# Projection, output, router and FFN products run on fp32 operands in place of split fp16 pairs, with the split tiles, their semaphores and the Pool work removed

A Trainium2 kernel in raw Bass, reviewed for correctness before it was run.

## The reference

~~~python
import numpy as np
import jax
import jax.numpy as jnp
def _softmax(x, axis=-1):
    return jax.nn.softmax(x, axis=axis)
def _gelu(x):
    return jax.nn.gelu(x, approximate=True)
def _silu(x):
    return jax.nn.silu(x)
def _sigmoid(x):
    return jax.nn.sigmoid(x)
def _layernorm(x, axis=-1, eps=1e-05):
    m = jnp.mean(x, axis=axis, keepdims=True)
    v = jnp.var(x, axis=axis, keepdims=True)
    return (x - m) / jnp.sqrt(v + eps)
def _scatter_add(tgt, idx, src, axis=0):
    return tgt.at[idx].add(src)
def _segment_sum(src, seg, n):
    return jax.ops.segment_sum(src, seg, n)
kernel_name = 'mk_sandwich_d1_jaxref_r4_c14b80'
def setup_inputs(seed: int=0):
    np.random.seed(seed)
    _w = jnp.asarray
    def _L0_attn_setup():
        import jax, jax.numpy as jnp
        import numpy as np
        D_MODEL = 256
        N_HEADS = 16
        HEAD_DIM = D_MODEL // N_HEADS
        MAX_LEN = 512
        BATCH = 2
        SEQ = 512
        key = jax.random.key(seed)
        ks = jax.random.split(key, 10)
        s = 1.0 / np.sqrt(D_MODEL)
        inp = {'x': jax.random.normal(ks[0], (BATCH, SEQ, D_MODEL), dtype=jnp.float32), 'Wq': jax.random.uniform(ks[1], (D_MODEL, D_MODEL), jnp.float32, -s, s), 'bq': jax.random.uniform(ks[2], (D_MODEL,), jnp.float32, -s, s), 'Wk': jax.random.uniform(ks[3], (D_MODEL, D_MODEL), jnp.float32, -s, s), 'bk': jax.random.uniform(ks[4], (D_MODEL,), jnp.float32, -s, s), 'Wv': jax.random.uniform(ks[5], (D_MODEL, D_MODEL), jnp.float32, -s, s), 'bv': jax.random.uniform(ks[6], (D_MODEL,), jnp.float32, -s, s), 'Wo': jax.random.uniform(ks[7], (D_MODEL, D_MODEL), jnp.float32, -s, s), 'bo': jax.random.uniform(ks[8], (D_MODEL,), jnp.float32, -s, s), 'rel_emb': jax.random.normal(ks[9], (MAX_LEN * 2 - 1, HEAD_DIM), dtype=jnp.float32)}
        return inp
    _L0_attn_in = _L0_attn_setup()
    def _L0_ffn_setup():
        import jax, jax.numpy as jnp
        import numpy as np
        B, S, D = (8, 1024, 256)
        E, R, K = (6, 16, 2)
        key = jax.random.key(seed)
        ks = jax.random.split(key, 9)
        sc = 0.02
        return {'x': jax.random.normal(ks[0], (B, S, D), jnp.float32), 'base_W': jax.random.normal(ks[1], (D, D), jnp.float32) * sc, 'base_b': jax.random.normal(ks[2], (D,), jnp.float32) * sc, 'shared_A': jax.random.normal(ks[3], (R, D), jnp.float32) * sc, 'shared_B': jax.random.normal(ks[4], (D, R), jnp.float32) * sc, 'routed_A': jax.random.normal(ks[5], (E, R, D), jnp.float32) * sc, 'routed_B': jax.random.normal(ks[6], (E, D, R), jnp.float32) * sc, 'router_W': jax.random.normal(ks[7], (E, D), jnp.float32) * sc, 'router_b': jax.random.normal(ks[8], (E,), jnp.float32) * sc}
    _L0_ffn_in = _L0_ffn_setup()
    _d = {'L0_attn_x': _L0_attn_in['x'], 'L0_attn_Wq': _L0_attn_in['Wq'], 'L0_attn_bq': _L0_attn_in['bq'], 'L0_attn_Wk': _L0_attn_in['Wk'], 'L0_attn_bk': _L0_attn_in['bk'], 'L0_attn_Wv': _L0_attn_in['Wv'], 'L0_attn_bv': _L0_attn_in['bv'], 'L0_attn_Wo': _L0_attn_in['Wo'], 'L0_attn_bo': _L0_attn_in['bo'], 'L0_attn_rel_emb': _L0_attn_in['rel_emb'], 'L0_ffn_base_W': _L0_ffn_in['base_W'], 'L0_ffn_base_b': _L0_ffn_in['base_b'], 'L0_ffn_shared_A': _L0_ffn_in['shared_A'], 'L0_ffn_shared_B': _L0_ffn_in['shared_B'], 'L0_ffn_routed_A': _L0_ffn_in['routed_A'], 'L0_ffn_routed_B': _L0_ffn_in['routed_B'], 'L0_ffn_router_W': _L0_ffn_in['router_W'], 'L0_ffn_router_b': _L0_ffn_in['router_b']}
    _x0 = _d['L0_attn_x']
    _d['L0_attn_x'] = jax.random.normal(jax.random.fold_in(jax.random.key(seed), 1), (16, 1024, 256), dtype=_x0.dtype)
    del _x0
    return _d
def reference(L0_attn_x, L0_attn_Wq, L0_attn_bq, L0_attn_Wk, L0_attn_bk, L0_attn_Wv, L0_attn_bv, L0_attn_Wo, L0_attn_bo, L0_attn_rel_emb, L0_ffn_base_W, L0_ffn_base_b, L0_ffn_shared_A, L0_ffn_shared_B, L0_ffn_routed_A, L0_ffn_routed_B, L0_ffn_router_W, L0_ffn_router_b):
    def _L0_attn_ref(x, Wq, bq, Wk, bk, Wv, bv, Wo, bo, rel_emb):
        import jax, jax.numpy as jnp
        import numpy as np
        D_MODEL = 256
        N_HEADS = 16
        HEAD_DIM = D_MODEL // N_HEADS
        MAX_LEN = 512
        BATCH = 2
        SEQ = 512
        B, L, _ = x.shape
        def lin(x, W, b):
            return jnp.einsum('bld,ed->ble', x, W) + b
        def split_heads(t):
            return t.reshape(B, L, N_HEADS, HEAD_DIM).transpose(0, 2, 1, 3)
        q = split_heads(lin(x, Wq, bq))
        k = split_heads(lin(x, Wk, bk))
        v = split_heads(lin(x, Wv, bv))
        r = jnp.arange(L)
        idx = r[None, :] - r[:, None] + (MAX_LEN - 1)
        rel = rel_emb[idx]
        qk = jnp.einsum('bhld,bhrd->bhlr', q, k) / np.sqrt(HEAD_DIM)
        qk = qk + jnp.einsum('bhld,lrd->bhlr', q, rel)
        att = jax.nn.softmax(qk, axis=-1)
        out = jnp.einsum('bhlr,bhrd->bhld', att, v)
        out = out.transpose(0, 2, 1, 3).reshape(B, L, D_MODEL)
        return lin(out, Wo, bo)
    def _L0_ffn_ref(x, base_W, base_b, shared_A, shared_B, routed_A, routed_B, router_W, router_b):
        import jax, jax.numpy as jnp
        import numpy as np
        B, S, D = (8, 1024, 256)
        E, R, K = (6, 16, 2)
        base_out = jax.lax.stop_gradient(jnp.einsum('bsi,oi->bso', x, base_W) + base_b)
        shared_out = jnp.einsum('bsr,or->bso', jnp.einsum('bsi,ri->bsr', x, shared_A), shared_B)
        logits = jnp.einsum('bsi,ei->bse', x, router_W) + router_b
        gate = jax.nn.softmax(logits, axis=-1)
        topk_w, topk_i = jax.lax.top_k(gate, K)
        sparse_w = jnp.sum(jax.nn.one_hot(topk_i, E, dtype=gate.dtype) * topk_w[..., None], axis=-2)
        sparse_w = sparse_w / (jnp.sum(sparse_w, axis=-1, keepdims=True) + 1e-06)
        h = jnp.einsum('bsi,eri->bser', x, routed_A)
        routed_outs = jnp.einsum('bser,eor->bseo', h, routed_B)
        routed_out = jnp.einsum('bseo,bse->bso', routed_outs, sparse_w)
        return base_out + shared_out + routed_out
    x = L0_attn_x
    x = x + _layernorm(_L0_attn_ref(_layernorm(x, axis=-1), L0_attn_Wq, L0_attn_bq, L0_attn_Wk, L0_attn_bk, L0_attn_Wv, L0_attn_bv, L0_attn_Wo, L0_attn_bo, L0_attn_rel_emb), axis=-1)
    x = x + _layernorm(_L0_ffn_ref(_layernorm(x, axis=-1), L0_ffn_base_W, L0_ffn_base_b, L0_ffn_shared_A, L0_ffn_shared_B, L0_ffn_routed_A, L0_ffn_routed_B, L0_ffn_router_W, L0_ffn_router_b), axis=-1)
    return x
_drawn_inputs = setup_inputs
def setup_inputs(seed=0):
    import zlib
    import numpy as np
    out = dict(_drawn_inputs(seed))
    spreads = {}
    factors = {}
    for name, (base, spread) in spreads.items():
        noise = np.random.default_rng([zlib.crc32(name.encode()), seed]).standard_normal(out[name].shape)
        drawn = base * np.exp(spread * noise) if base else spread * noise
        out[name] = jnp.asarray(drawn.astype(out[name].dtype))
    for name, factor in factors.items():
        out[name] = (out[name] * factor).astype(out[name].dtype)
    return out
~~~

## The kernel before

This version passed the check below.

Parts that the change does not touch are left out, as marked.

~~~python
from contextlib import ExitStack
import numpy as np
import concourse.bass as bass
from concourse import mybir
B, L, D = 16, 1024, 256
H, HD = 16, 16
MAX_LEN = 512
NREL = 2 * MAX_LEN - 1
E, R = 6, 16
P = 128
NT = B * L // P
TPB = L // P
JC = L // P
NJP = JC // 2
IW = 32
NI = P // IW
NG = NJP * NI
ROWS = 96
SPLIT = (0, 0, 1)
SPLIT_ST = (0, 1, 0)
TWC = 3 * P
NU = 2 * L
NA = R + E * R
NH = NA + E
EPS = 1e-5
NBUF = 3
def buffer(t, g):
    return (t * NG + g) % NBUF
def sandwich_kernel(nc, x, wqT, bq, wkT, bk, wvT, bv, woT, bo, relT, baseT, base_b,
                    shAT, shBT, roAT, roBT, rtT, rtb, out):
    f32, f16 = mybir.dt.float32, mybir.dt.float16
    ALU = mybir.AluOpType
    ACT = mybir.ActivationFunctionType
    AX = mybir.AxisListType
    qk_s = nc.dram_tensor("qk_s", (2, 2, B + 1, D, L), f16, kind="Internal").ap()
    v_s = nc.dram_tensor("v_s", ((B + 1) * TPB, P, H * 32), f32, kind="Internal").ap()
    t_s = nc.dram_tensor("t_s", (2, HD, NU + 1), f16, kind="Internal").ap()
    tw_s = nc.dram_tensor("tw_s", (ROWS, NU), f16, kind="Internal").ap()
    ctx = ExitStack()
    with ctx:
        def sb(name, shape, dt=f32):
            return ctx.enter_context(nc.sbuf_tensor(name, shape, dt))
        def sem(name):
            return ctx.enter_context(nc.semaphore(name))
# ... lines 45 to 49 left out
        mask_r = sb("mask_r", [ROWS, H, IW], f16)
        tri = sb("tri", [P, E, E])
        mhalf = sb("mhalf", [P, 1])
        eps = sb("eps", [P, 1])
        one = sb("one", [P, 1])
        w_q = sb("w_q", [P, 2, D])
        w_k = sb("w_k", [P, 2, D])
        w_v = sb("w_v", [P, 2, D])
        w_o = sb("w_o", [P, 2, D])
        w_base = sb("w_base", [P, 2, D])
        w_a = sb("w_a", [P, 2, NH])
        w_b = sb("w_b", [NA, D])
        w_q2 = sb("w_q2", [P, 2, 2, D], f16)
        w_k2 = sb("w_k2", [P, 2, 2, D], f16)
        w_v2 = sb("w_v2", [P, 2, 2, D], f16)
        w_o2 = sb("w_o2", [P, 2, 2, D], f16)
        w_base2 = sb("w_base2", [P, 2, 2, D], f16)
        w_a2 = sb("w_a2", [P, 2, 2, NH], f16)
        w_b2 = sb("w_b2", [NA, 2, D], f16)
        b_qk = sb("b_qk", [P, 4])
        b_v = sb("b_v", [P, D])
        b_o = sb("b_o", [P, D])
        b_base = sb("b_base", [P, D])
        b_rt = sb("b_rt", [P, E])
        relf = sb("relf", [HD, NREL])
        tf = sb("tf", [HD, NU + 1])
        th = sb("th", [HD, NU + 1], f16)
        tl = sb("tl", [HD, NU + 1], f16)
        tw = sb("tw", [ROWS, NJP, TWC], f16)
        ks = sb("ks", [ROWS, H // 2, L], f16)
        vs = sb("vs", [P, JC, H, 32])
# ... lines 81 to 87 left out
        nmm = sb("nmm", [P, H, IW], f16)
        ot = sb("ot", [P, 4, P])
        parts = sb("parts", [P, NJP, H, 17])
        nmt = sb("nmt", [P, NJP, H])
        nmin = sb("nmin", [P, H])
        dm = sb("dm", [P, NJP, H])
        wst = sb("wst", [P, NJP, H])
        wp = sb("wp", [P, NJP, H, 17])
        osum = sb("osum", [P, H, 17])
        rden = sb("rden", [P, H])
        o = sb("o", [P, H, HD])
        oT = sb("oT", [P, 2, P])
        oT2 = sb("oT2", [P, 2, 2, P], f16)
        xin = sb("xin", [P, D])
        xn = sb("xn", [P, D])
        xT = sb("xT", [P, 2, P])
        xT2 = sb("xT2", [P, 2, 2, P], f16)
        st0 = sb("st0", [P, 6])
        mv0 = sb("mv0", [P, 2])
        ve0 = sb("ve0", [P, 1])
        rs0 = sb("rs0", [P, 1])
        qkf = sb("qkf", [P, 4, P])
        qkb = sb("qkb", [P, 4, P])
        qkh = sb("qkh", [P, 4, P], f16)
        qkl = sb("qkl", [P, 4, P], f16)
        vf = sb("vf", [P, D])
        vpad = sb("vpad", [P, H, 32])
        xr = sb("xr", [P, D])
        y0 = sb("y0", [P, D])
        y = sb("y", [P, D])
        yn = sb("yn", [P, D])
        x1 = sb("x1", [P, D])
        x1b = sb("x1b", [P, D])
        xn1 = sb("xn1", [P, D])
        x1T = sb("x1T", [P, 2, P])
        x1T2 = sb("x1T2", [P, 2, 2, P], f16)
        st1 = sb("st1", [P, 6])
        mv1 = sb("mv1", [P, 2])
        ve1 = sb("ve1", [P, 1])
        rs1 = sb("rs1", [P, 1])
        st2 = sb("st2", [P, 6])
        mv2 = sb("mv2", [P, 2])
        ve2 = sb("ve2", [P, 1])
        rs2 = sb("rs2", [P, 1])
        st3 = sb("st3", [P, 6])
        mv3 = sb("mv3", [P, 2])
        ve3 = sb("ve3", [P, 1])
        rs3 = sb("rs3", [P, 1])
        hf = sb("hf", [P, NH])
        lg = sb("lg", [P, E])
        nlm = sb("nlm", [P, 1])
# ... lines 139 to 142 left out
        cgt = sb("cgt", [P, E, E])
        ceq = sb("ceq", [P, E, E])
        ceqt = sb("ceqt", [P, E, E])
        cadd = sb("cadd", [P, E, E])
        rank = sb("rank", [P, E])
        sw = sb("sw", [P, E])
        ssum = sb("ssum", [P, 1])
        ssume = sb("ssume", [P, 1])
        rss = sb("rss", [P, 1])
        swn = sb("swn", [P, E])
        hw = sb("hw", [P, NA])
        hT = sb("hT", [NA, P])
        hT2 = sb("hT2", [NA, 2, P], f16)
        osum2 = sb("osum2", [P, 2, H, 17])
        y20 = sb("y20", [P, D])
        y2 = sb("y2", [P, D])
        y2n = sb("y2n", [P, D])
        res = sb("res", [P, D])
        sc = ctx.enter_context(nc.psum_tensor("sc", [P, 6, 512], f32))
        pw = ctx.enter_context(nc.psum_tensor("pw", [P, 512], f32))
        pm = ctx.enter_context(nc.psum_tensor("pm", [P, 512], f32))
        p_max = pm[0:H, 0:P]
        p_n = pm[:, P:2 * P]
        p_t = pm[:, 2 * P:4 * P]
        s_const = sem("s_const")
        s_cpool = sem("s_cpool")
        s_cdve = sem("s_cdve")
        s_tsplit = sem("s_tsplit")
        s_tst = sem("s_tst")
# ... lines 172 to 192 left out
        s_oTp = sem("s_oTp")
        s_oT = sem("s_oT")
        s_wo = sem("s_wo")
        s_y0 = sem("s_y0")
        s_nmtp = sem("s_nmtp")
# ... lines 198 to 205 left out
        s_x1Tp = sem("s_x1Tp")
        s_x1T = sem("s_x1T")
        s_x1b = sem("s_x1b")
        s_hp = sem("s_hp")
        s_hf = sem("s_hf")
        s_lg = sem("s_lg")
        s_eg = sem("s_eg")
        s_hw = sem("s_hw")
        s_hTp = sem("s_hTp")
        s_hT = sem("s_hT")
        s_y2p = sem("s_y2p")
        s_y20 = sem("s_y20")
# ... lines 218 to 224 left out
        s_xn = sem("s_xn")
        s_xTp = sem("s_xTp")
        s_xT = sem("s_xT")
        s_qkp = sem("s_qkp")
        s_qkf = sem("s_qkf")
        s_qks = sem("s_qks")
        s_qkst = sem("s_qkst")
        s_vp = sem("s_vp")
        s_vf = sem("s_vf")
        s_v = sem("s_v")
        s_vst = sem("s_vst")
        s_nmr = sem("s_nmr")
        s_oT2 = sem("s_oT2")
        s_xT2 = sem("s_xT2")
        s_x1T2 = sem("s_x1T2")
        s_hT2 = sem("s_hT2")
        s_y = sem("s_y")
        s_yn = sem("s_yn")
        s_y2 = sem("s_y2")
        s_y2n = sem("s_y2n")
        s_step = sem("s_step")
        N_CONST = 20 * 16
        block = ctx.enter_context(nc.Block())
        def batch_of(t):
            return t // TPB
        assert (NT - 2) % NBUF == 0
        def passes(eng, tile):
            tile(-TPB, 0, att=False, proj=True, a=False, b=False)
# ... lines 253 to 256 left out
            with nc.Fori(2, NT, NBUF, engines=(eng.engine,), hint_back_edge=True) as t:
                for k in range(NBUF):
                    tile(t + k, t + (k + TPB), att=True, proj=True, a=True, b=True, ph=(2 + k) % NBUF)
            tile(NT, None, att=False, proj=False, a=True, b=True, ph=NT % NBUF)
            tile(NT + 1, None, att=False, proj=False, a=False, b=True)
        @block.sync
        def _(sp):
            def const(dst, src):
                sp.dma_start(dst, src).then_inc(s_const, 16)
            def two(a):
                return a.rearrange("(c p) n -> p c n", p=P)
            sp.sem_inc(s_out, 16)
            const(relf[:, :], relT)
            for dst, src in ((w_q, wqT), (w_k, wkT), (w_v, wvT), (w_o, woT), (w_base, baseT)):
                const(dst[:, :, :], two(src))
            const(w_a[:, :, 0:R], two(shAT))
            const(w_a[:, :, R:NA], two(roAT))
            const(w_a[:, :, NA:NH], two(rtT))
            const(w_b[0:R, :], shBT)
            const(w_b[R:NA, :], roBT)
            for c in range(2):
                const(b_qk[:, c:c + 1], bq[c * P:(c + 1) * P].rearrange("(p a) -> p a", a=1))
                const(b_qk[:, 2 + c:3 + c], bk[c * P:(c + 1) * P].rearrange("(p a) -> p a", a=1))
            for dst, src in ((b_v, bv), (b_o, bo), (b_base, base_b), (b_rt, rtb)):
                const(dst[:, :], src.rearrange("(a n) -> a n", a=1).to_broadcast((P, src.shape[0])))
            const(xin[:, :], x[0:P, :])
            assert N_CONST == 16 * 20
# ... lines 284 to 289 left out
            for s in range(2):
                for k, part in enumerate(SPLIT_ST):
                    r = (3 * s + k) * HD
                    sp.dma_start(tw_s[r:r + HD, :], t_s[part, :, 1 - s:1 - s + NU]).then_inc(s_tws, 16)
            sp.wait_ge(s_tws, 6 * 16)
            def load_window(it, jp):
# ... lines 296 to 318 left out
            def after(sem, value):
                sp.wait_ge(sem, value)
                sp.sem_inc(s_step, 1)
            def tile(b, it, att, proj, a, bb, new=False, last=False, end=False, wrap=False, first=False):
                t = b * TPB + it
                n = t + TPB
# ... lines 325 to 380 left out
                if proj:
                    after(s_v, n + 1)
                    dst = v_s[n] if isinstance(n, int) else v_s[bass.ds(n, 1)].rearrange("a p f -> (a p) f")
                    sp.dma_start(dst, vpad[:, :, :].rearrange("p h d -> p (h d)")).then_inc(s_vst, 16)
                if last and not end:
                    after(s_pv, t * NJP + 3)
# ... lines 387 to 428 left out
        def _(pool):
# ... lines 430 to 441 left out
            g.memset(nmm[:, :, :], 0.0)
            pool.drain()
            def keep(v, op, base, pattern, mult):
                g.affine_select(out=v, in_=v, compare_op=op, fill=0.0, base=base, pattern=pattern,
                                channel_multiplier=mult)
            keep(ident[:, :], ALU.is_equal, 0, [[-1, P]], 1)
            keep(ident16[:, :], ALU.is_equal, 0, [[-1, H]], 1)
# ... lines 449 to 457 left out
            keep(tri[:, :, :], ALU.is_gt, 0, [[1, E], [-1, E]], 0)
            pool.drain().then_inc(s_cpool, 1)
            def mask(i):
                src = raw[:, :, i * IW:(i + 1) * IW]
                g.tensor_tensor(qm[:, i, :, :], src, mask_q[:, :, :], ALU.mult)
                g.tensor_tensor(rm[:, i, :, :, :].rearrange("p i h s -> p h i s"),
                                src.rearrange("p h (i s) -> p h i s", s=2),
                                mask_r[:, :, :].rearrange("p h (i s) -> p h i s", s=2),
                                ALU.mult).then_inc(s_mask, 1)
            def rstd(dst, mv, ve):
                g.tensor_tensor(ve[:, :], mv[:, 1:2], eps[:, :], ALU.add)
                pool.drain()
                return g.tensor_tensor(dst[:, :], ve[:, :], mhalf[:, :], ALU.pow)
            def split(two, whole, inc):
                g.tensor_tensor(two[0], whole, ones_like(whole), ALU.mult)
                pool.drain()
                g.tensor_tensor(two[1], whole, two[0], ALU.subtract).then_inc(inc, 1)
            def ones_like(x):
                return one[0:x.shape[0], :].to_broadcast(tuple(x.shape))
            def flat(x):
                return x.rearrange("p c i -> p (c i)")
            def tile(t, n, att, proj, a, b, ph=None):
                if att:
                    if isinstance(t, int) and t == 0:
                        pool.wait_ge(s_raw, 96)
                        for i in range(NI - 1):
                            mask(i)
                    pool.wait_ge(s_scores, t * NG)
                    mask(NI - 1)
                if b:
                    pool.wait_ge(s_x1T, t - 1)
                    split([flat(x1T2[:, k, :, :]) for k in range(2)], flat(x1T[:, :, :]), s_x1T2)
                    g.tensor_copy(x1b[:, :], x1[:, :])
                if proj:
                    pool.wait_ge(s_xT, n + 1)
                    split([flat(xT2[:, k, :, :]) for k in range(2)], flat(xT[:, :, :]), s_xT2)
                    pool.wait_ge(s_mv0, n + 2)
                    rstd(rs0, mv0, ve0).then_inc(s_rs0, 1)
                if a:
                    pool.wait_ge(s_wst, t)
                    pool.wait_ge(s_part, t * NJP)
                    g.tensor_tensor(wp[:, :, :, :].rearrange("p j h d -> p (j h) d"),
                                    parts[:, :, :, :].rearrange("p j h d -> p (j h) d"),
                                    wst[:, :, :].rearrange("p j (h a) -> p (j h) a", a=1)
                                    .to_broadcast((P, NJP * H, 17)), ALU.mult).then_inc(s_wp, 1)
                    pool.drain()
                    wf = wp[:, :, :, :].rearrange("p j h d -> p (j h d)")
                    o2 = osum2[:, :, :, :].rearrange("p j h d -> p (j h d)")
                    n2 = 2 * H * 17
                    g.tensor_tensor(o2, wf[:, 0:n2], wf[:, n2:2 * n2], ALU.add)
                    pool.drain()
                    g.tensor_tensor(osum[:, :, :].rearrange("p h d -> p (h d)"), o2[:, 0:n2 // 2],
                                    o2[:, n2 // 2:n2], ALU.add).then_inc(s_osum, 1)
                if proj:
                    pool.wait_ge(s_qkf, n + 1)
                    g.tensor_tensor(qkb[:, :, :], qkf[:, :, :],
                                    b_qk[:, :].rearrange("p (e a) -> p e a", a=1).to_broadcast((P, 4, P)), ALU.add)
                    pool.drain()
                    pool.wait_ge(s_qkst, n * 64)
                    split([flat(qkh[:, :, :]), flat(qkl[:, :, :])], flat(qkb[:, :, :]), s_qks)
                if a:
                    pool.wait_ge(s_oT, t)
                    split([flat(oT2[:, k, :, :]) for k in range(2)], flat(oT[:, :, :]), s_oT2)
                if proj:
                    pool.wait_ge(s_vst, n * 16)
                    pool.wait_ge(s_vf, n + 1)
                    g.tensor_tensor(vpad[:, :, 0:HD], vf[:, :].rearrange("p (h d) -> p h d", d=HD),
                                    b_v[:, :].rearrange("p (h d) -> p h d", d=HD), ALU.add).then_inc(s_v, 1)
                if b:
                    pool.wait_ge(s_hT, t - 1)
                    split([hT2[:, 0, :], hT2[:, 1, :]], hT[:, :], s_hT2)
                if a:
                    pool.wait_ge(s_y0, t)
                    g.tensor_tensor(y[:, :], y0[:, :], b_o[:, :], ALU.add).then_inc(s_y, 1)
                if b:
                    pool.wait_ge(s_y20, t - 1)
                    g.tensor_tensor(y2[:, :], y20[:, :], b_base[:, :], ALU.add).then_inc(s_y2, 1)
                if a:
                    pool.wait_ge(s_mv1, t)
                    rstd(rs1, mv1, ve1).then_inc(s_rs1, 1)
                if b:
                    pool.wait_ge(s_mv3, t - 1)
                    rstd(rs3, mv3, ve3).then_inc(s_rs3, 1)
# ... lines 541 to 563 left out
        def _(pe):
            mm = nc.tensor.matmul
            pe.wait_ge(s_const, N_CONST)
            pe.wait_ge(s_cpool, 1)
            pe.wait_ge(s_cdve, 1)
            def scores(g, c, buf):
                jp, i = divmod(g, NI)
# ... lines 571 to 573 left out
                for h in range(H // 2):
                    last = mm(bank[:, 2 * h * IW:(2 * h + 2) * IW], ks[:, h, j:j + P],
                              qm[:, i, 2 * h:2 * h + 2, :].rearrange("p h i -> p (h i)"),
                              start=(h == 0), stop=False, skip_group_check=True)
                for k in range(IW // 2):
                    u = P - 1 - (i * IW + 2 * k) + c * P
                    last = mm(out3[:, :, 2 * k:2 * k + 2], tw[:, jp, u:u + P], rm[:, i, k, :, :],
                              start=False, stop=False, skip_group_check=True)
                return last
            def transpose_max(g_count):
                pe.wait_ge(s_rmax, g_count)
                nc.tensor.transpose(p_max, r2[:, :], ident[:, :]).then_inc(s_maxT, 1)
            def shift(buf, g_count):
                pe.wait_ge(s_nm, g_count)
                for c in range(2):
                    last = mm(sc[:, 2 * buf + c, :], ones16[:, :],
                              nmm[:, :, :].rearrange("p h i -> p (h i)"),
                              start=False, stop=True, skip_group_check=True)
                last.then_inc(s_shift, 1)
            def pv(jp, half):
                for col in (2 * half, 2 * half + 1):
                    for c in range(2):
                        for q in range(4):
                            h = 4 * col + q
                            last = mm(pw[32 * q:32 * q + 32, col * P:(col + 1) * P], vs[:, 2 * jp + c, h, :],
                                      prob[:, jp % 2, c, h, :], start=(c == 0), stop=(c == 1))
                return last
            def transpose_parts(stage):
                pe.wait_ge(s_ot, stage + 1)
                for col in range(4):
                    last = nc.tensor.transpose(pw[:, col * P:(col + 1) * P], ot[:, col, :], ident[:, :])
                last.then_inc(s_ott, 1)
            def transpose2(dst, src):
                for c in range(2):
                    last = nc.tensor.transpose(dst[:, c * P:(c + 1) * P], src[:, c * P:(c + 1) * P],
                                               ident[:, :])
                return last
            def product(dst, *pairs):
                steps = [(lhs(i), rhs(j)) for lhs, rhs in pairs for i, j in ((0, 0), (0, 1), (1, 0))]
                for m, (lhs, rhs) in enumerate(steps):
                    last = mm(dst, lhs, rhs, start=(m == 0), stop=(m == len(steps) - 1))
                return last
            def both(lhs, rhs, cols=slice(None)):
                return [(lambda i, c=c: lhs[:, i, c, cols], lambda j, c=c: rhs[:, j, c, :]) for c in range(2)]
            def mixed(t, g, att, a, b):
                jp, k = divmod(g, NI)
                if k == 1 and (a if jp == 0 else att):
                    mm(p_n[:, 0:H], nm[:, (jp - 1) % 2, :], ident16[:, :], start=True, stop=True)\
                        .then_inc(s_nmtp, 1)
                    return s_nmt, t * NJP + jp
                if g == 0 and b:
                    pe.wait_ge(s_xn1, t - 1)
                    transpose2(p_t, xn1).then_inc(s_x1Tp, 1)
                    return s_x1T, t - 1
                if g == 3 and b:
                    pe.wait_ge(s_x1T2, t - 1)
                    product(p_t[:, 0:NH], *both(x1T2, w_a2)).then_inc(s_hp, 1)
                    return s_hf, t - 1
                if g == 8 and a:
                    pe.wait_ge(s_o, t)
                    transpose2(p_t, o[:, :, :].rearrange("p h d -> p (h d)")).then_inc(s_oTp, 1)
                    return s_oT, t
                if g == 11 and a:
                    pe.wait_ge(s_oT2, t)
                    product(p_t, *both(oT2, w_o2)).then_inc(s_wo, 1)
                    return s_y0, t
                if g == 10 and b:
                    pe.wait_ge(s_hw, t - 1)
                    nc.tensor.transpose(p_n[0:NA, :], hw[:, :], ident[:, :]).then_inc(s_hTp, 1)
                    return s_hT, t - 1
                if g == 12 and b:
                    pe.wait_ge(s_hT2, t - 1)
                    product(p_t, *both(x1T2, w_base2), (lambda i: hT2[:, i, :], lambda j: w_b2[:, j, :]))\
                        .then_inc(s_y2p, 1)
                    return s_y20, t - 1
                return None
            def wide(t, n, g, att, proj, a):
                jp, k = divmod(g, NI)
                if k and (a if jp == 0 else att):
                    pj = (jp - 1) % NJP
                    if k == 1:
                        pe.wait_ge(s_exp, t * NG + g - 1)
                        pe.wait_ge(s_vs[pj], batch_of(t - 1 if jp == 0 else t) * 16 + 16)
                        if proj and jp < 3:
                            pe.wait_ge((s_xT, s_qkf, s_vf)[jp], n + 1)
                        else:
                            pe.wait_ge(s_part, t * NJP + jp - 1)
                        pv(pj, 0)
                    elif k == 2:
                        pv(pj, 1).then_inc(s_pv, 1)
                    else:
                        transpose_parts(t * NJP + jp - 1)
                if k == 0 and jp < 3 and proj:
                    if a if jp == 0 else att:
                        pe.wait_ge(s_part, t * NJP + jp - 1)
                    elif jp == 0:
                        pe.wait_ge(s_vf, n)
                    if jp == 0:
                        pe.wait_ge(s_xn, n + 1)
                        transpose2(pw[:, 0:2 * P], xn).then_inc(s_xTp, 1)
                    elif jp == 1:
                        pe.wait_ge(s_xT2, n + 1)
                        for m, w in enumerate((w_q2, w_k2)):
                            for e in range(2):
                                last = product(pw[:, (2 * m + e) * P:(2 * m + e + 1) * P],
                                               *both(w, xT2, slice(e * P, (e + 1) * P)))
                        last.then_inc(s_qkp, 1)
                    else:
                        pe.wait_ge(s_qkf, n + 1)
                        product(pw[:, 0:D], *both(xT2, w_v2)).then_inc(s_vp, 1)
            def tile(t, n, att, proj, a, b, ph=None):
                read = None
                for g in range(NG):
                    jp, k = divmod(g, NI)
                    old = a if g == 0 else att
                    if att:
                        if k == 0:
                            pe.wait_ge(s_tw[jp], t * 16 + 16)
                            pe.wait_ge(s_ks[jp], batch_of(t) * 96 + 96)
                        if jp == 0:
                            pe.wait_ge(s_mask, t * NI + k + 1)
                        free = t * NG + g - NBUF + 1
                        if not (isinstance(free, int) and free <= 0):
                            pe.wait_ge(s_exp, free)
                        scores(g, 0, buffer(ph, g))
                    if read is not None:
                        pe.wait_ge(*read)
                    if old:
                        transpose_max(t * NG + g)
# ... lines 703 to 707 left out
                    if old:
                        pe.wait_ge(s_nmr, t * NG + g)
                    read = mixed(t, g, att, a, b)
                    if not wide_first:
                        wide(t, n, g, att, proj, a)
                    if old:
                        shift(buffer(ph, g - 1), t * NG + g)
            passes(pe, tile)
        @block.scalar
        def _(act):
            A = nc.scalar.activation
            act.wait_ge(s_const, N_CONST)
            act.wait_ge(s_cdve, 1)
            def copy(dst, src):
                return A(dst, src, ACT.Copy)
            def exp(g, buf, count, free):
                jp, i = divmod(g, NI)
# ... lines 725 to 730 left out
            def before(g, t, ph):
                pg = (g - 1) % NG
                exp(pg, buffer(ph, g - 1), t * NG + g, (t - 1 if g == 0 else t) * NJP + pg // NI - 1)
            def tile(t, n, att, proj, a, b, ph=None):
                for g in range(NG):
                    jp, k = divmod(g, NI)
# ... lines 737 to 744 left out
                    if g == 0 and b:
                        act.wait_ge(s_x1Tp, t - 1)
                        copy(x1T[:, :, :].rearrange("p c i -> p (c i)"), p_t).then_inc(s_x1T, 1)
                    if g == 3 and b:
                        act.wait_ge(s_hp, t - 1)
                        copy(hf[:, :], p_t[:, 0:NH]).then_inc(s_hf, 1)
                    if g == 10 and b:
                        act.wait_ge(s_hTp, t - 1)
                        copy(hT[:, :], p_n[0:NA, :]).then_inc(s_hT, 1)
                    if g == 11 and a:
                        act.wait_ge(s_wo, t)
                        copy(y0[:, :], p_t).then_inc(s_y0, 1)
                    if g == 12 and b:
                        act.wait_ge(s_y2p, t - 1)
                        copy(y20[:, :], p_t).then_inc(s_y20, 1)
                    if g == 2 and a:
                        act.wait_ge(s_dm, t)
# ... lines 762 to 765 left out
                    if k == 2 and old:
                        act.wait_ge(s_pv, stage + 1)
                        copy(ot[:, :, :].rearrange("p c i -> p (c i)"), pw[:, :]).then_inc(s_ot, 1)
                    if k == 3 and old:
                        act.wait_ge(s_ott, stage + 1)
                        if jp == 1 and a:
                            act.wait_ge(s_wp, t)
                        copy(parts[:, pj, :, :],
                             pw[:, :].rearrange("p (h d) -> p h d", d=32)[:, :, 0:17]).then_inc(s_part, 1)
                    if g == 0 and proj:
                        act.wait_ge(s_xTp, n + 1)
                        copy(xT[:, :, :].rearrange("p c i -> p (c i)"), pw[:, 0:2 * P]).then_inc(s_xT, 1)
                    if g == 4 and proj:
                        act.wait_ge(s_qkp, n + 1)
                        act.wait_ge(s_qks, n)
                        copy(qkf[:, :, :].rearrange("p e i -> p (e i)"), pw[:, :]).then_inc(s_qkf, 1)
                    if g == 8 and proj:
                        act.wait_ge(s_vp, n + 1)
                        act.wait_ge(s_v, n)
                        copy(vf[:, :], pw[:, 0:D]).then_inc(s_vf, 1)
                    if g == 8 and a:
                        act.wait_ge(s_oTp, t)
                        copy(oT[:, :, :].rearrange("p c i -> p (c i)"), p_t).then_inc(s_oT, 1)
                    if a if g == 0 else att:
                        before(g, t, ph)
            passes(act, tile)
        @block.vector
        def _(dve):
            v = nc.vector
            def stats(st, mv, src):
                v.bn_stats(st[:, :], src)
                dve.drain()
                return v.bn_aggr(mv[:, :], st[:, :])
            def normal(dst, src, mv, rs):
                return v.tensor_scalar(dst, src, mv[:, 0:1], rs[:, 0:1], ALU.subtract, ALU.mult)
            dve.wait_ge(s_const, N_CONST)
            stats(st0, mv0, xin[:, :]).then_inc(s_mv0, 1)
            v.tensor_scalar(w_k[:, :, :], w_k[:, :, :], HD ** -0.5, None, ALU.mult)
            v.tensor_scalar(b_qk[:, 2:4], b_qk[:, 2:4], HD ** -0.5, None, ALU.mult)
            dve.drain()
            weights = ((w_q, w_q2), (w_k, w_k2), (w_v, w_v2), (w_o, w_o2), (w_base, w_base2), (w_a, w_a2))
            for w, w2 in weights:
                v.tensor_copy(w2[:, 0, :, :], w[:, :, :])
            v.tensor_copy(w_b2[:, 0, :], w_b[:, :])
            dve.drain()
            for w, w2 in weights:
                v.tensor_tensor(w2[:, 1, :, :], w[:, :, :], w2[:, 0, :, :], ALU.subtract)
            v.tensor_tensor(w_b2[:, 1, :], w_b[:, :], w_b2[:, 0, :], ALU.subtract).then_inc(s_cdve, 1)
            dve.wait_ge(s_rs0, 1)
            normal(xn[:, :], xin[:, :], mv0, rs0).then_inc(s_xn, 1)
            v.memset(tf[:, 0:1], 0.0)
            v.tensor_copy(tf[:, 1:1 + MAX_LEN], relf[:, NREL - MAX_LEN:NREL])
            v.tensor_copy(tf[:, 1 + MAX_LEN:1 + MAX_LEN + NREL], relf[:, :])
            v.tensor_copy(tf[:, 1 + MAX_LEN + NREL:NU + 1],
                          relf[:, NREL - 1:NREL].to_broadcast((HD, NU - MAX_LEN - NREL)))
            dve.drain()
            v.tensor_copy(th[:, :], tf[:, :]).then_inc(s_tsplit, 1)
            dve.drain()
            v.tensor_tensor(tl[:, :], tf[:, :], th[:, :], ALU.subtract).then_inc(s_tsplit, 1)
            dve.wait_ge(s_cpool, 1)
            def maxima(buf, count):
                dve.wait_ge(s_scores, count)
                v.tensor_reduce(r1[:, :], sc[:, 2 * buf:2 * buf + 2, :].rearrange("p c (h i) -> p (c h) i", i=IW),
                                axis=AX.X, op=ALU.max, apply_transpose=True)
                dve.drain()
                v.tensor_tensor(r2[:, :], r1[:, 0:H], r1[:, H:2 * H], ALU.max).then_inc(s_rmax, 1)
            def spread(g, count):
# ... lines 833 to 835 left out
                v.tensor_reduce(part, p_max.rearrange("h (q i) -> h i q", i=IW), axis=AX.X, op=ALU.max,
                                negate=True).then_inc(s_nmr, 1)
                dve.drain()
                v.tensor_tensor(nmm[0:H, :, :], part.rearrange("h (a i) -> h a i", a=1)
                                .to_broadcast((H, H, IW)), mask_h[:, :, :], ALU.mult).then_inc(s_nm, 1)
            def side(g, t, n, proj, a, b):
                if g == 1 and a:
                    dve.wait_ge(s_nmt, t * NJP)
                    v.tensor_reduce(nmin[:, :], nmt[:, :, :].rearrange("p j h -> p h j"), axis=AX.X,
                                    op=ALU.min)
                    dve.drain()
                    v.tensor_tensor(dm[:, :, :], nmin[:, :].rearrange("p (a h) -> p a h", a=1)
                                    .to_broadcast((P, NJP, H)), nmt[:, :, :], ALU.subtract).then_inc(s_dm, 1)
                if g == 2 and proj:
                    dve.wait_ge(s_x, (n + 1) * 16)
# ... lines 851 to 855 left out
                if g == 4 and b:
                    dve.wait_ge(s_hf, t - 1)
                    v.tensor_tensor(lg[:, :], hf[:, NA:NH], b_rt[:, :], ALU.add)
                    dve.drain()
                    v.tensor_reduce(nlm[:, :], lg[:, :], axis=AX.X, op=ALU.max, negate=True).then_inc(s_lg, 1)
                if g == 5 and b:
                    dve.wait_ge(s_eg, t - 1)
                    v.reciprocal(rg[:, :], gsum[:, :])
                    dve.drain()
                    v.tensor_scalar(gate[:, :], eg[:, :], rg[:, 0:1], None, ALU.mult)
                    ge = gate[:, :].rearrange("p (e a) -> p e a", a=1).to_broadcast((P, E, E))
# ... lines 867 to 877 left out
                if g == 7 and a:
# ... lines 879 to 881 left out
                    v.tensor_tensor(o[:, :, :], osum[:, :, 0:HD], rden[:, :].rearrange("p (h a) -> p h a", a=1)
                                    .to_broadcast((P, H, HD)), ALU.mult).then_inc(s_o, 1)
                if g == 7 and b:
                    dve.drain()
# ... lines 886 to 893 left out
                if g == 9 and b:
# ... lines 895 to 899 left out
                    v.tensor_tensor(hw[:, R:NA].rearrange("p (e r) -> p e r", r=R),
                                    hf[:, R:NA].rearrange("p (e r) -> p e r", r=R),
                                    swn[:, :].rearrange("p (e a) -> p e a", a=1).to_broadcast((P, E, R)),
                                    ALU.mult).then_inc(s_hw, 1)
                if g == 12 and a:
                    dve.wait_ge(s_y, t)
# ... lines 906 to 918 left out
                if g == 15 and a:
                    dve.wait_ge(s_rs2, t)
                    normal(xn1[:, :], x1[:, :], mv2, rs2).then_inc(s_xn1, 1)
            def tile(t, n, att, proj, a, b, ph=None):
                for g in range(NG):
                    if a if g == 0 else att:
# ... lines 925 to 929 left out
def kernel(**inputs):
# ... lines 931 to 949 left out
    for name, array in laid.items():
        arrays[name] = np.ascontiguousarray(array)
        aps[name] = nc.dram_tensor(name, arrays[name].shape, mybir.dt.from_np(arrays[name].dtype),
                                   kind="ExternalInput").ap()
    out = nc.dram_tensor("out", (B * L, D), mybir.dt.float32, kind="ExternalOutput").ap()
# ... lines 955 to 958 left out
~~~

## The change

The dense products (q, k, v, output projection, LoRA/router and base FFN) were each three fp16 matmuls over high and low halves that GpSimd and VectorE prepared. This version feeds the fp32 tiles `xT`, `x1T`, `oT`, `hT` and the fp32 weights directly to TensorE. That drops the `*2` tiles, four semaphores and four Pool splits per tile. TensorE now waits on ScalarE's own copy semaphores, and `s_cdve` moves to the scaling of `b_qk`.

~~~diff
--- before.py
+++ after.py
@@ -58,15 +58,8 @@
         w_o = sb("w_o", [P, 2, D])
         w_base = sb("w_base", [P, 2, D])
         w_a = sb("w_a", [P, 2, NH])
         w_b = sb("w_b", [NA, D])
-        w_q2 = sb("w_q2", [P, 2, 2, D], f16)
-        w_k2 = sb("w_k2", [P, 2, 2, D], f16)
-        w_v2 = sb("w_v2", [P, 2, 2, D], f16)
-        w_o2 = sb("w_o2", [P, 2, 2, D], f16)
-        w_base2 = sb("w_base2", [P, 2, 2, D], f16)
-        w_a2 = sb("w_a2", [P, 2, 2, NH], f16)
-        w_b2 = sb("w_b2", [NA, 2, D], f16)
         b_qk = sb("b_qk", [P, 4])
         b_v = sb("b_v", [P, D])
         b_o = sb("b_o", [P, D])
         b_base = sb("b_base", [P, D])
@@ -96,13 +89,11 @@
         osum = sb("osum", [P, H, 17])
         rden = sb("rden", [P, H])
         o = sb("o", [P, H, HD])
         oT = sb("oT", [P, 2, P])
-        oT2 = sb("oT2", [P, 2, 2, P], f16)
         xin = sb("xin", [P, D])
         xn = sb("xn", [P, D])
         xT = sb("xT", [P, 2, P])
-        xT2 = sb("xT2", [P, 2, 2, P], f16)
         st0 = sb("st0", [P, 6])
         mv0 = sb("mv0", [P, 2])
         ve0 = sb("ve0", [P, 1])
         rs0 = sb("rs0", [P, 1])
@@ -119,9 +110,8 @@
         x1 = sb("x1", [P, D])
         x1b = sb("x1b", [P, D])
         xn1 = sb("xn1", [P, D])
         x1T = sb("x1T", [P, 2, P])
-        x1T2 = sb("x1T2", [P, 2, 2, P], f16)
         st1 = sb("st1", [P, 6])
         mv1 = sb("mv1", [P, 2])
         ve1 = sb("ve1", [P, 1])
         rs1 = sb("rs1", [P, 1])
@@ -151,9 +141,8 @@
         rss = sb("rss", [P, 1])
         swn = sb("swn", [P, E])
         hw = sb("hw", [P, NA])
         hT = sb("hT", [NA, P])
-        hT2 = sb("hT2", [NA, 2, P], f16)
         osum2 = sb("osum2", [P, 2, H, 17])
         y20 = sb("y20", [P, D])
         y2 = sb("y2", [P, D])
         y2n = sb("y2n", [P, D])
@@ -233,12 +222,8 @@
         s_vf = sem("s_vf")
         s_v = sem("s_v")
         s_vst = sem("s_vst")
         s_nmr = sem("s_nmr")
-        s_oT2 = sem("s_oT2")
-        s_xT2 = sem("s_xT2")
-        s_x1T2 = sem("s_x1T2")
-        s_hT2 = sem("s_hT2")
         s_y = sem("s_y")
         s_yn = sem("s_yn")
         s_y2 = sem("s_y2")
         s_y2n = sem("s_y2n")
@@ -485,13 +470,10 @@
                     pool.wait_ge(s_scores, t * NG)
                     mask(NI - 1)
                 if b:
                     pool.wait_ge(s_x1T, t - 1)
-                    split([flat(x1T2[:, k, :, :]) for k in range(2)], flat(x1T[:, :, :]), s_x1T2)
                     g.tensor_copy(x1b[:, :], x1[:, :])
                 if proj:
-                    pool.wait_ge(s_xT, n + 1)
-                    split([flat(xT2[:, k, :, :]) for k in range(2)], flat(xT[:, :, :]), s_xT2)
                     pool.wait_ge(s_mv0, n + 2)
                     rstd(rs0, mv0, ve0).then_inc(s_rs0, 1)
                 if a:
                     pool.wait_ge(s_wst, t)
@@ -514,19 +496,13 @@
                                     b_qk[:, :].rearrange("p (e a) -> p e a", a=1).to_broadcast((P, 4, P)), ALU.add)
                     pool.drain()
                     pool.wait_ge(s_qkst, n * 64)
                     split([flat(qkh[:, :, :]), flat(qkl[:, :, :])], flat(qkb[:, :, :]), s_qks)
-                if a:
-                    pool.wait_ge(s_oT, t)
-                    split([flat(oT2[:, k, :, :]) for k in range(2)], flat(oT[:, :, :]), s_oT2)
                 if proj:
                     pool.wait_ge(s_vst, n * 16)
                     pool.wait_ge(s_vf, n + 1)
                     g.tensor_tensor(vpad[:, :, 0:HD], vf[:, :].rearrange("p (h d) -> p h d", d=HD),
                                     b_v[:, :].rearrange("p (h d) -> p h d", d=HD), ALU.add).then_inc(s_v, 1)
-                if b:
-                    pool.wait_ge(s_hT, t - 1)
-                    split([hT2[:, 0, :], hT2[:, 1, :]], hT[:, :], s_hT2)
                 if a:
                     pool.wait_ge(s_y0, t)
                     g.tensor_tensor(y[:, :], y0[:, :], b_o[:, :], ALU.add).then_inc(s_y, 1)
                 if b:
@@ -608,14 +584,13 @@
                     last = nc.tensor.transpose(dst[:, c * P:(c + 1) * P], src[:, c * P:(c + 1) * P],
                                                ident[:, :])
                 return last
             def product(dst, *pairs):
-                steps = [(lhs(i), rhs(j)) for lhs, rhs in pairs for i, j in ((0, 0), (0, 1), (1, 0))]
-                for m, (lhs, rhs) in enumerate(steps):
-                    last = mm(dst, lhs, rhs, start=(m == 0), stop=(m == len(steps) - 1))
+                for m, (lhs, rhs) in enumerate(pairs):
+                    last = mm(dst, lhs, rhs, start=(m == 0), stop=(m == len(pairs) - 1))
                 return last
             def both(lhs, rhs, cols=slice(None)):
-                return [(lambda i, c=c: lhs[:, i, c, cols], lambda j, c=c: rhs[:, j, c, :]) for c in range(2)]
+                return [(lhs[:, c, cols], rhs[:, c, :]) for c in range(2)]
             def mixed(t, g, att, a, b):
                 jp, k = divmod(g, NI)
                 if k == 1 and (a if jp == 0 else att):
                     mm(p_n[:, 0:H], nm[:, (jp - 1) % 2, :], ident16[:, :], start=True, stop=True)\
@@ -625,26 +600,26 @@
                     pe.wait_ge(s_xn1, t - 1)
                     transpose2(p_t, xn1).then_inc(s_x1Tp, 1)
                     return s_x1T, t - 1
                 if g == 3 and b:
-                    pe.wait_ge(s_x1T2, t - 1)
-                    product(p_t[:, 0:NH], *both(x1T2, w_a2)).then_inc(s_hp, 1)
+                    pe.wait_ge(s_x1T, t - 1)
+                    product(p_t[:, 0:NH], *both(x1T, w_a)).then_inc(s_hp, 1)
                     return s_hf, t - 1
                 if g == 8 and a:
                     pe.wait_ge(s_o, t)
                     transpose2(p_t, o[:, :, :].rearrange("p h d -> p (h d)")).then_inc(s_oTp, 1)
                     return s_oT, t
                 if g == 11 and a:
-                    pe.wait_ge(s_oT2, t)
-                    product(p_t, *both(oT2, w_o2)).then_inc(s_wo, 1)
+                    pe.wait_ge(s_oT, t)
+                    product(p_t, *both(oT, w_o)).then_inc(s_wo, 1)
                     return s_y0, t
                 if g == 10 and b:
                     pe.wait_ge(s_hw, t - 1)
                     nc.tensor.transpose(p_n[0:NA, :], hw[:, :], ident[:, :]).then_inc(s_hTp, 1)
                     return s_hT, t - 1
                 if g == 12 and b:
-                    pe.wait_ge(s_hT2, t - 1)
-                    product(p_t, *both(x1T2, w_base2), (lambda i: hT2[:, i, :], lambda j: w_b2[:, j, :]))\
+                    pe.wait_ge(s_hT, t - 1)
+                    product(p_t, *both(x1T, w_base), (hT[:, :], w_b[:, :]))\
                         .then_inc(s_y2p, 1)
                     return s_y20, t - 1
                 return None
             def wide(t, n, g, att, proj, a):
@@ -671,17 +646,17 @@
                     if jp == 0:
                         pe.wait_ge(s_xn, n + 1)
                         transpose2(pw[:, 0:2 * P], xn).then_inc(s_xTp, 1)
                     elif jp == 1:
-                        pe.wait_ge(s_xT2, n + 1)
-                        for m, w in enumerate((w_q2, w_k2)):
+                        pe.wait_ge(s_xT, n + 1)
+                        for m, w in enumerate((w_q, w_k)):
                             for e in range(2):
                                 last = product(pw[:, (2 * m + e) * P:(2 * m + e + 1) * P],
-                                               *both(w, xT2, slice(e * P, (e + 1) * P)))
+                                               *both(w, xT, slice(e * P, (e + 1) * P)))
                         last.then_inc(s_qkp, 1)
                     else:
                         pe.wait_ge(s_qkf, n + 1)
-                        product(pw[:, 0:D], *both(xT2, w_v2)).then_inc(s_vp, 1)
+                        product(pw[:, 0:D], *both(xT, w_v)).then_inc(s_vp, 1)
             def tile(t, n, att, proj, a, b, ph=None):
                 read = None
                 for g in range(NG):
                     jp, k = divmod(g, NI)
@@ -800,18 +775,10 @@
                 return v.tensor_scalar(dst, src, mv[:, 0:1], rs[:, 0:1], ALU.subtract, ALU.mult)
             dve.wait_ge(s_const, N_CONST)
             stats(st0, mv0, xin[:, :]).then_inc(s_mv0, 1)
             v.tensor_scalar(w_k[:, :, :], w_k[:, :, :], HD ** -0.5, None, ALU.mult)
-            v.tensor_scalar(b_qk[:, 2:4], b_qk[:, 2:4], HD ** -0.5, None, ALU.mult)
+            v.tensor_scalar(b_qk[:, 2:4], b_qk[:, 2:4], HD ** -0.5, None, ALU.mult).then_inc(s_cdve, 1)
             dve.drain()
-            weights = ((w_q, w_q2), (w_k, w_k2), (w_v, w_v2), (w_o, w_o2), (w_base, w_base2), (w_a, w_a2))
-            for w, w2 in weights:
-                v.tensor_copy(w2[:, 0, :, :], w[:, :, :])
-            v.tensor_copy(w_b2[:, 0, :], w_b[:, :])
-            dve.drain()
-            for w, w2 in weights:
-                v.tensor_tensor(w2[:, 1, :, :], w[:, :, :], w2[:, 0, :, :], ALU.subtract)
-            v.tensor_tensor(w_b2[:, 1, :], w_b[:, :], w_b2[:, 0, :], ALU.subtract).then_inc(s_cdve, 1)
             dve.wait_ge(s_rs0, 1)
             normal(xn[:, :], xin[:, :], mv0, rs0).then_inc(s_xn, 1)
             v.memset(tf[:, 0:1], 0.0)
             v.tensor_copy(tf[:, 1:1 + MAX_LEN], relf[:, NREL - MAX_LEN:NREL])
~~~

## The check

The check is the build for the chip, then a run in the instruction-level simulator with its race detector on. The run must end, and the outputs must be finite and agree with the reference within bounds. The ways it can end:

A. it passes
B. a data race: two accesses to the same memory (SBUF, PSUM or DRAM) that nothing orders, a PSUM bank conflict among them
C. a semaphore race: a wait that different increments can meet, or an increment or clear that is not ordered with a wait and can change what the wait sees
D. deadlock or hang: instructions wait on each other for ever, whether the build finds the cycle, the simulator stops, or the run times out
E. NaN or inf turns up in an output or on the way
F. wrong values: finite, but they differ from the reference by more than the check allows
G. a read of memory that was never written or still holds another tile's data, or an access out of bounds
H. the build refuses the kernel: no space, an operand or instruction that the hardware rules do not allow, or a check of the builder such as low-precision accumulation
I. the chip stops the program with an error

## The review, before the run

The main risk is ordering that used to pass through GpSimd. TensorE waited on `s_xT2`, `s_x1T2`, `s_oT2` and `s_hT2`, so it inherited Pool's progress. It now waits only on ScalarE.

**Transposed tiles, now read directly by TensorE.**
- `xT`: ScalarE writes it at g=0, and TensorE reads it at g=4 and g=8. ScalarE passes `act.wait_ge(s_vp, n + 1)` at g=8 before its next `xT` write. Safe.
- `x1T` and `hT`: the last reader is the g=12 product. ScalarE waits on `s_y2p` at g=12 before it writes either again. Safe.
- `oT`: the reader is the g=11 product, and ScalarE waits on `s_wo` at g=11. Safe.
- The new read-side waits (`s_xT, n + 1`; `s_x1T, t - 1`; `s_oT, t`; `s_hT, t - 1`) carry the counts that Pool used. Each is weaker than the wait it replaces, so no new cycle can form.

**Buffers that relied on Pool's position.**
- `y0`: ScalarE's write for t must follow Pool's `y` add for t-1. `s_wo` t follows `s_oT`, `s_oTp`, `s_o` and `s_osum` t. Pool issues that `osum` after the t-1 add. Closed.
- `y20`: the write follows `s_y2p`, `s_hT`, `s_hTp` and `s_hw`. VectorE issues `hw` after the previous tile's `y2` statistics, which need `s_y2`. Closed, assuming the omitted `mv3` code waits on `s_y2`.
- `osum`: Pool's next write follows its own `s_y0` wait, which implies that `o` was consumed.
- `qkf` and `vf` keep the explicit waits `s_qks, n` and `s_v, n`; `parts` keeps `s_wp`.
- `x1b`: `pool.wait_ge(s_x1T, t - 1)` stays in front of the copy. In `tile(NT + 1, ...)`, with only `b` set, the drain inside `rstd(rs3, ...)` still follows the copy.
- `pw`: the q/k product overwrites the region ScalarE copied to `xT`; the direct `s_xT` wait covers that.

**Least trusted place: `xn`.** Pool used to wait for `s_xT, n + 1` before computing `rs0` for the next tile. `s_rs0` therefore implied that TensorE had finished transposing `xn`. That implication is gone.

In the projection-only tiles VectorE has no attention work tying it to TensorE. If its rewrite of `xn` waited only on `s_rs0, n + 2`, it would race with `transpose2(pw[:, 0:2 * P], xn)`. The VectorE code is among five omitted lines. The statistics, the branch, the `s_rs0` wait and the `normal` call fill four of them. The fifth is most naturally an explicit wait on `s_xTp, n + 1`, which would close this.

**`s_cdve`.** It now sits on the `b_qk` scaling, one instruction after `w_k` is scaled in place. VectorE is strict FIFO, so completion of the second covers the first. The passing version already relied on this: one increment on the last of seven undrained subtracts. Pool reads `b_qk` only after `s_qkf`, and ScalarE waited on `s_cdve` before producing that.

**Drains lost with the splits.** `qkb`, `ve0`, `wp` and `osum2` still have a drain between each write and its dependent read, and in the full tiles `rstd` drains before the next tile reuses them. The `x1b` rewrite after an earlier residual read is at worst a same-engine write-after-read on matching partitions.

**Shapes and rules.** `both` gives `lhs[:, c, cols]` and `rhs[:, c, :]`, contracting 128 partitions. The extra pair `(hT[:, :], w_b[:, :])` contracts 112. Outputs stay within 256 columns of one bank. `start` falls only on the first pair, and no other accumulation group is open in `pm` or `pw`. Both operands are fp32 throughout. `w_a` and `w_b` are fully loaded under `s_const`. SBUF use only falls.

**Numerics.** The old product dropped the low-by-low term, so fp32 products are at least as accurate. `w_k` is scaled before use, as before. A near-tie in the top-2 routing could in principle flip, but that is rare.

Chances: A 80%, B 11%, C 1%, D 1%, E 1%, F 3%, G 1%, H 2%, I 0%.

Forecast: A.

## The result

The version failed with a data race.

~~~text
RaceCondition: Single-core race (core 0)
WRITE(x1b) without proper synchronization with prior op READ(x1b) which is Pool instruction #147, but this WRITE is only synchronized with Pool instructions through #142.
Prior Instruction I-1722 :  PL TensorTensor wait:S[s_out]>=R[Pool_tmp_1719] out=[dt.float32@res_set:[[256, 128], [1, 256]]] in=[dt.float32@y2n_set:[[256, 128], [1, 256]], dt.float32@x1b_set:[[256, 128], [1, 256]]] op=AluOpType.add  update:S[s_res]++1
Current Instruction I-1731 :  PL TensorCopy wait:S[s_x1T]>=R[Pool_Pool_passes_fori_1631_i_snap_1635] out=[dt.float32@x1b_set:[[256, 128], [1, 256]]] in=[dt.float32@x1_set:[[256, 128], [1, 256]]] 
~~~

## The repair

A later version passed the same check. Against the failing version:

~~~diff
--- before.py
+++ after.py
@@ -465,18 +465,19 @@
                 if att:
                     if isinstance(t, int) and t == 0:
                         pool.wait_ge(s_raw, 96)
                         for i in range(NI - 1):
                             mask(i)
                     pool.wait_ge(s_scores, t * NG)
                     mask(NI - 1)
                 if b:
                     pool.wait_ge(s_x1T, t - 1)
+                    pool.drain()
                     g.tensor_copy(x1b[:, :], x1[:, :])
                 if proj:
                     pool.wait_ge(s_mv0, n + 2)
                     rstd(rs0, mv0, ve0).then_inc(s_rs0, 1)
                 if a:
                     pool.wait_ge(s_wst, t)
                     pool.wait_ge(s_part, t * NJP)
                     g.tensor_tensor(wp[:, :, :, :].rearrange("p j h d -> p (j h) d"),
                                     parts[:, :, :, :].rearrange("p j h d -> p (j h) d"),
~~~

## Why

The fault is a lost drain between two Pool instructions that use the same tile `x1b`. One is the residual add that reads `x1b` (I-1722 in the message: inputs `y2n` and `x1b`, update `s_res`). The other is the copy that refills it, `g.tensor_copy(x1b[:, :], x1[:, :])` (I-1731).

Before the change, the `b` branch near the top of Pool's `tile` ran these in order:

- `pool.wait_ge(s_x1T, t - 1)`
- `split([flat(x1T2[:, k, :, :]) for k in range(2)], flat(x1T[:, :, :]), s_x1T2)`
- `g.tensor_copy(x1b[:, :], x1[:, :])`

`split` contains `pool.drain()` between its two `tensor_tensor` calls. That drain was there so that the second half could read `two[0]`. It also stood after the previous tile's residual add and before the `x1b` copy, so it ordered the old read before the new write.

The change removed the whole `split` call and its drain with it. In a full tile, the Pool code printed from the top of `tile` to the copy is now `pool.wait_ge(s_scores, t * NG)`, the two multiplies of `mask(NI - 1)`, the wait on `s_x1T`, and the copy. None of these is a drain.

The remaining waits do not cover the read either. The add signals `s_res`. Its own wait on `s_out` protects `res`, and the next wait of that kind comes with the next residual add, after the copy. The wait on `s_x1T` follows ScalarE's copy of the transposed `xn1`. That chain reaches back to Pool through `s_rs2`, but not to the residual add.

The tool says the same in its own count: the read is Pool instruction #147, and the write is synchronized with Pool only through #142. The evidence does not settle what #142 is. It could be covered by a drain in an `rstd`, or by the chain through `s_rs2` and `s_x1T`; the lines between `rstd(rs3, ...)` and the end of Pool's block are left out.

The repair is one line, `pool.drain()`, placed after the `s_x1T` wait and directly before the copy. It makes Pool wait for its earlier instructions, the residual add among them, before it overwrites `x1b`. It restores the order that the drain inside `split` used to give, so it is a real ordering and not a way round the checker. Any place after the residual add and before the copy would do the same in principle (not run). The version with this line passed.

The other parts of the change are not involved:

- The fp32 operands.
- The new TensorE waits on `s_xT`, `s_x1T`, `s_oT` and `s_hT`.
- The moved `s_cdve` increment.
- The three other removed splits.

The repair leaves them all as they were. The order of `xn`, which the review doubted most, also stayed unchanged in the passing version.

## On a chip

Harm on a chip is not shown and looks unlikely, though it was not run there. The Trainium skill's "GPSIMD Engine Reference" says that each core serves the same 16 partitions of every instruction, starts the next when its share of the last is finished, and that the stale-read hazard concerns partitions a different core wrote. Here both instructions cover all 128 partitions of `x1b` in the same layout, so by inference each core reads its part before it overwrites it, and the checker asks for more order than this case seems to need.

## The review in hindsight

The review reached the exact place and dismissed it: "The `x1b` rewrite after an earlier residual read is at worst a same-engine write-after-read on matching partitions." It assumed, without checking, that program order on Pool is enough for the race detector. The same paragraph relies on drains for reuse ("`rstd` drains before the next tile reuses them"), so the rule it applied to `ve0` was not applied to `x1b`.

The code gave the hint, though the residual add itself is among the lines left out. The removed `split` sat directly before `g.tensor_copy(x1b[:, :], x1[:, :])` and held the only drain printed between the top of Pool's `tile` and that copy. In its `x1b` bullet the review looked for a drain only after the copy, saying the one in `rstd(rs3, ...)` "still follows the copy". What mattered was whether a drain or a semaphore chain still came before the copy and after the last reader.

The doubt went to `xn` instead. The passing version leaves that path unchanged, so it was not a fault under this check. Letter B received 11%.

## What to carry to other kernels

When a helper that contains a drain is removed, list every pair of same-engine accesses that the drain separated, including pairs unrelated to the helper's own data and pairs that reach back into the previous tile. In this run the detector counted a write after a read on Pool as a race when neither a drain nor a semaphore chain ordered the two, even though the partitions match. Check from the last reader forward to the overwrite, and do not treat a data hazard on Pool as closed by program order.
